# A change to a kernel

A Trainium2 kernel in raw Bass. Each change is traced through the code before it is run; then its result is given, and at the end why.

## The inputs

From the reference program:

~~~python
kernel_name = 'mk_gnn_resnorm_d4_gnn_r8_49c298'
~~~

The reference program's inputs, by name, type and shape:

~~~text
x: float32 [12500, 32]
src: int32 [412500]
dst: int32 [412500]
edge_attr_32: float32 [412500, 32]
edge_weight: float32 [412500]
L1_gnn_eps: float32 [5]
L1_gnn_W1: float32 [5, 32, 32]
L1_gnn_b1: float32 [5, 32]
L1_gnn_W2: float32 [5, 32, 32]
L1_gnn_b2: float32 [5, 32]
L2_gnn_weight: float32 [32, 32]
L3_gnn_w_src: float32 [32]
L3_gnn_w_tgt: float32 [32]
L3_gnn_gate_bias: float32 [1]
~~~

## The kernel

This version passes the check below. Parts that the changes do not touch are left out, as marked.

~~~python
from contextlib import ExitStack
import concourse.bass as bass
from concourse import mybir
F32 = mybir.dt.float32
BF16 = mybir.dt.bfloat16
I32 = mybir.dt.int32
ALU = mybir.AluOpType
ACT = mybir.ActivationFunctionType
X = mybir.AxisListType.X
P = 128
D = 32
G = 62
EC = P * G
HB = 98
NP = HB * P
BG = 14
BPC = HB // BG
ROWS = P * HB
REC = D + 1
WIN = 256
YA = D + 1
BANK = 512
EPS = 1e-5
TILE = 125
QUAD = 4
FILLS = 16
RUN = 8
class Chunk:
    def __init__(self, turn, slot):
        self.turn, self.slot = turn, slot
        self.number = 2 * turn + slot
class Block:
    def __init__(self, turn, place):
        self.turn, self.place = turn, place
        self.number = 14 * turn + place
        self.chunk = 2 * turn + place // BPC
        self.par = place // BPC
        self.b = place % BPC
        self.slot = place % 2
        self.h0 = BG * self.b
    def ahead(self, k):
        return Block(self.turn + (self.place + k) // 14, (self.place + k) % 14)
def build_program(nc, x, src, dst, edge_attr, edge_weight, eps, w1, b1, w2, b2, w_lin, w_src, w_tgt,
                  gate_bias, out):
    N = x.shape[0]
    E = src.shape[0]
    L = eps.shape[0]
    NCH = -(-E // EC)
    TURNS = NCH // 2
    BLOCKS = NCH * BPC
    FULL = (NCH - 1) * EC
    LAST_P = (E - FULL) // G
    LAST_G = (E - FULL) % G
    NT = NP + 2 * P
    QUADS = E // (QUAD * TILE)
    TILES = QUAD * QUADS
    REST = N - (P - 1) * HB
    assert NCH % 2 == 0 and x.shape[1] == D and 0 < REST <= HB
    assert 96 <= LAST_P < P - 1 and LAST_G > 0 and E % (QUAD * TILE) == 0
    slot_dram = [nc.dram_tensor(f"slot_table{c}", (ROWS + EC, REC), F32, kind="Internal").ap() for c in range(NCH)]
    row_dram = nc.dram_tensor("row_table", (NCH, 2, HB, P), BF16, kind="Internal").ap()
    w_dram = nc.dram_tensor("slot_weight", (NCH, P, HB), F32, kind="Internal").ap()
    x2p_dram = nc.dram_tensor("x2_parts", (NT, 3 * D), BF16, kind="Internal").ap()
    bp_dram = nc.dram_tensor("target_parts", (NT, 4), BF16, kind="Internal").ap()
    t_dram = nc.dram_tensor("node_table", (NT, D), F32, kind="Internal").ap()
    y_dram = nc.dram_tensor("gated_table", (NT, D + 2), F32, kind="Internal").ap()
    z_dram = nc.dram_tensor("sum_table", (NT, REC), F32, kind="Internal").ap()
    with ExitStack() as ctx:
        def sb(name, shape, dt=F32, scope=ctx):
            return scope.enter_context(nc.sbuf_tensor(name, shape, dt))
        def sem(name):
            return ctx.enter_context(nc.semaphore(name))
        banks = ctx.enter_context(nc.psum_tensor("banks", [P, 8, BANK], F32))
# ... lines 74 to 77 left out
        part_col = sb("part_col", [P, 3])
        iota_d = sb("iota_d", [P, WIN, 2], BF16)
        iota_r = sb("iota_r", [P, P, 2], BF16)
        zeros = sb("zeros", [P, BG * REC // 2])
        eps_col = sb("eps_col", [P, 1])
# ... lines 83 to 95 left out
        dl = sb("dl", [P, NCH, G], BF16, sort)
        iota_h = sb("iota_h", [P, HB, 2], BF16, sort)
        spread = sb("spread", [NCH, 1], F32, sort)
        below = sb("below", [P, P], BF16, sort)
        band = sb("band", [P, 2 * P], BF16, sort)
        earlier = sb("earlier", [P, G, P], BF16, sort)
# ... lines 102 to 123 left out
        before = sb("before", [P, 2, 31, HB, 2], BF16, sort)
# ... lines 125 to 132 left out
        hot_t = sb("hot_t", [P, 2, BG * P], BF16, mid)
        hot_d = sb("hot_d", [P, 2, BG // 2, WIN, 2], BF16, mid)
        msg = sb("msg", [P, 2, BG, 3 * D], BF16, mid)
        total = sb("total", [P, 2, BG, D], F32, mid)
# ... lines 137 to 146 left out
        hot_td = sb("hot_td", [P, 2, 2, BG * P], BF16, late)
        hot_d3 = sb("hot_d3", [P, 2, BG // 2, WIN, 2], BF16, late)
        hot_s = hot_d3[:, :, :, 0:P, :]
        total3 = sb("total3", [P, 2, BG, D], F32, late)
# ... lines 151 to 182 left out
        class GeneralRoom:
            def __init__(self, words):
                at = [0]
                def take(n, dt=F32):
                    at[0] += n
                    piece = words[0:TILE, at[0] - n:at[0]]
                    return piece if dt is F32 else piece.bitcast(dt)
                self.ends = take(2 * QUAD, I32).rearrange("p (a j) -> p a j", a=2)
                self.attr = take(QUAD * D).rearrange("p (j f) -> p j f", f=D)
                self.weight = take(QUAD)
                self.got, self.got2 = take(D + 2), take(D + 2)
                self.key, self.dump, self.count, self.logit, self.moved = (take(1), take(1), take(1), take(1),
                                                                           take(1))
                self.target = take(1, I32)
                self.wide, self.same, self.lower = take(TILE), take(TILE), take(TILE)
                self.msg, self.totals = take(REC), take(REC)
        gen = GeneralRoom(agg)
        room01 = NodeRoom(lo_bc, hot_d)
        room23 = NodeRoom(dl_bc, hot_d3)
        rooms = (room01, room01, room23, room23)
        grid = banks[:, :, :].rearrange("p c n -> p (c n)")[:, 0:HB * D].rearrange("p (b f) -> p b f", f=D)
        groups = [range(h, min(h + 4, HB)) for h in range(0, HB, 4)]
        made, numbered, edges_in, x_in, cleared = (sem("made"), sem("numbered"), sem("edges_in"),
                                                   sem("x_in"), sem("cleared"))
        lows_made, lows_turned, base_made, base_spread, digits_made = (
            sem("lows_made"), sem("lows_turned"), sem("base_made"), sem("base_spread"), sem("digits_made"))
        hot_h_made, grouped, group_copied, prefixed, prefix_copied = (
            sem("hot_h_made"), sem("grouped"), sem("group_copied"), sem("prefixed"), sem("prefix_copied"))
        ranked, moved_made, moved_done, lodl_made, rows_turned, rows_copied = (
            sem("ranked"), sem("moved_made"), sem("moved_done"), sem("lodl_made"), sem("rows_turned"),
            sem("rows_copied"))
        rows_out = [sem(f"rows_out{s}") for s in (0, 1)]
        recs_in = [sem(f"recs_in{s}") for s in (0, 1)]
        slots_zeroed = [sem(f"slots_zeroed{s}") for s in (0, 1)]
        scattered = [sem(f"scattered{s}") for s in (0, 1)]
        staged = sem("staged")
        worst_made, worst_summed, flagged = sem("worst_made"), sem("worst_summed"), sem("flagged")
        hot_t_made = [sem(f"hot_t_made{q}") for q in range(4)]
        hot_d_made = [sem(f"hot_d_made{q}") for q in range(4)]
        gathered = [sem(f"gathered{q}") for q in range(4)]
# ... lines 223 to 262 left out
        def wait_alone(eng, semaphore, value):
            eng.wait_ge(semaphore, value)
            eng.sem_inc(passed, 1)
        def chunks(eng, first=0):
            with eng.Fori(first, TURNS - 1) as i:
                for slot in (0, 1):
                    yield Chunk(i, slot), False
            for slot in (0, 1):
                yield Chunk(TURNS - 1, slot), slot == 1
        def sweep(eng):
            with eng.Fori(0, TURNS - 1) as i:
                for place in range(14):
                    yield Block(i, place), 14
            for place in range(14):
                yield Block(TURNS - 1, place), 13 - place
        def straight():
            for n in range(BLOCKS):
                yield Block(n // 14, n % 14), BLOCKS - 1 - n
        def window_base(eng, entry):
            reg = eng.alloc_register(nc.get_next_instruction_name() + "_base")
            eng.load([reg], windows[0:1, bass.ds(entry, 1)])
            return eng.snap(reg, donate=True, min_val=0, max_val=NP)
        def fast_or_general(eng, fast, general):
            eng.wait_ge(flagged, 1)
            irregular = eng.value_load(flag[0:1, 0:1], min_val=0, max_val=1)
            with eng.If(irregular < 1):
                fast()
            with eng.Else():
                general()
        def node_view(table, cols):
            return table[0:NP, cols].rearrange("(l h) f -> l h f", h=HB)
        row = lambda v: v.rearrange("(a n) -> a n", a=1)
        last_layer = L - 1
        general_tables = (x, t_dram[0:N, :], t_dram[0:N, :], y_dram[0:N, :])
        block = ctx.enter_context(nc.Block())
        @block.sync
        def _(sp):
# ... lines 300 to 311 left out
            def zero_slots(c):
                sp.dma_start(slot_dram[c.number][0:ROWS, :].rearrange(
                    "(p r) q -> p (r q)", p=P).rearrange("p (a w) -> p a w", a=BG),
                    zeros[:, :].unsqueeze(1).to_broadcast([P, BG, BG * REC // 2])
                ).then_inc(slots_zeroed[c.slot], 16)
            def load_recs(c):
                sp.dma_start(recs[:, c.slot, :, 0:D],
                             edge_attr[bass.ds(c.number * EC, EC), :].rearrange("(p g) f -> p g f", g=G)
                             ).then_inc(recs_in[c.slot], 16)
                sp.dma_start(w_now[:, c.slot, :],
                             edge_weight[bass.ds(c.number * EC, EC)].rearrange("(p g) -> p g", g=G)
                             ).then_inc(recs_in[c.slot], 16)
# ... lines 324 to 350 left out
            for number in range(2, NCH):
# ... lines 352 to 354 left out
                if number < NCH - 1:
                    load_recs(c)
                else:
                    load_last_recs(c)
            sp.wait_ge(nodes_zeroed, 32)
            def load_params(layer):
                room = rooms[layer]
                if layer == 1:
                    sp.wait_ge(params_cleared[1], 2)
                    for q in range(4):
# ... lines 365 to 367 left out
                        sp.dma_start(room.b1_col[d, :], b1[last_layer, :].rearrange("(n a) -> n a", a=1)
                                     ).then_inc(params_in[1], 16)
                    sp.dma_start(room.b2_all, b2[last_layer:last_layer + 1, :].to_broadcast([P, D])
                                 ).then_inc(params_in[1], 16)
                    sp.dma_start(room.scale, row(eps)[:, last_layer:last_layer + 1].to_broadcast([P, 1])
                                 ).then_inc(params_in[1], 16)
                if layer == 2:
                    sp.wait_ge(params_cleared[2], 1)
                    for q in range(4):
                        d = slice(q * D, (q + 1) * D)
                        sp.dma_start(room.wt[d, 0, d], w_lin).then_inc(params_in[2], 16)
                    sp.dma_start(room.vec_src, row(w_src).to_broadcast([P, D])).then_inc(params_in[2], 16)
                    sp.dma_start(room.vec_tgt, row(w_tgt).to_broadcast([P, D])).then_inc(params_in[2], 16)
                    sp.dma_start(room.bias, row(gate_bias).to_broadcast([P, 1])).then_inc(params_in[2], 16)
            def store_out():
                sp.wait_ge(ready[3], 1)
                sp.dma_start(out[0:(P - 1) * HB, :].rearrange("(l h) f -> l h f", h=HB), xs[0:P - 1, :, :]
                             ).then_inc(stored[3], 16)
                sp.dma_start(out[(P - 1) * HB:N, :].rearrange("(l h) f -> l h f", h=REST), xs[P - 1:P, 0:REST, :]
                             ).then_inc(stored[3], 16)
                sp.wait_ge(stored[3], 32)
            def load_dl(blk):
                sp.dma_start(dl_bc[:, blk.b, :],
                             row_dram[bass.ds(blk.chunk, 1), 1, blk.h0:blk.h0 + BG, :]
                             .rearrange("c h r -> c (h r)").to_broadcast([P, BG * P])
                             ).then_inc(dl_in[blk.b], 16)
            def load_lo3(blk):
                sp.dma_start(lo_bc3[:, blk.b, :],
                             row_dram[bass.ds(blk.chunk, 1), 0, blk.h0:blk.h0 + BG, :]
                             .rearrange("c h r -> c (h r)").to_broadcast([P, BG * P])
                             ).then_inc(lo_in[blk.b], 16)
            def load_chunk(q, chunk, par):
                base = window_base(sp, chunk + 1)
                if q == 0:
                    sp.dma_start(x_win[:, par, :, :], x2p_dram[bass.ds(base, WIN), :].rearrange(
                        "(a p) f -> p a f", p=P)).then_inc(chunk_in[0][par], 16)
                    sp.dma_start(w_chunk[:, par, :], w_dram[bass.ds(chunk, 1), :, :].rearrange(
                        "c p h -> (c p) h")).then_inc(chunk_in[0][par], 16)
                else:
                    with nc.allow_non_contiguous_dma(reason="rows of four"):
                        sp.dma_start(b_win[:, par, :, :], bp_dram[bass.ds(base, WIN), :].rearrange(
                            "(a p) f -> p a f", p=P)).then_inc(chunk_in[1][par], 16)
            def fast():
# ... lines 411 to 444 left out
            def load_tiles(layer):
                if layer == 0:
                    sp.sem_inc(quads_done, 1)
                with sp.Fori(0, QUADS) as t:
                    sp.wait_ge(quads_done, t + (QUADS * layer + 1))
                    edges = lambda v: v[bass.ds(t * (QUAD * TILE), QUAD * TILE)].rearrange("(p j) -> p j", j=QUAD)
                    sp.dma_start(gen.ends[:, 0, :], edges(src)).then_inc(ends_in[layer], 16)
                    sp.dma_start(gen.ends[:, 1, :], edges(dst)).then_inc(ends_in[layer], 16)
# ... lines 453 to 457 left out
            def general():
                for layer in range(4):
                    sp.dma_start(z_dram.rearrange("(p a) q -> p a q", p=P),
                                 zeros[:, 0:REC].unsqueeze(1).to_broadcast([P, NT // P, REC])).then_inc(z_zeroed, 16)
                    load_tiles(layer)
                    sp.wait_ge(tiles_done, layer + 1)
                    sp.dma_start(rooms[layer].hs, node_view(z_dram, slice(0, D))).then_inc(z_back, 16)
                    if layer == 2:
                        with nc.allow_non_contiguous_dma(reason="one word per node"):
                            sp.dma_start(deg[:, :].unsqueeze(2), node_view(z_dram, slice(D, D + 1))
                                         ).then_inc(z_back, 16)
                    load_params(layer)
# ... lines 470 to 474 left out
                    if layer == 2:
                        sp.dma_start(node_view(y_dram, slice(0, D)), room23.hs).then_inc(stored[2], 16)
                        with nc.allow_non_contiguous_dma(reason="one word per node"):
                            sp.dma_start(node_view(y_dram, slice(D, D + 1)), room23.a.unsqueeze(2)
                                         ).then_inc(stored[2], 16)
                            sp.dma_start(node_view(y_dram, slice(D + 1, D + 2)), room23.b.unsqueeze(2)
                                         ).then_inc(stored[2], 16)
                        sp.wait_ge(stored[2], 48)
# ... lines 483 to 485 left out
        def _(pool):
# ... lines 487 to 497 left out
            for tile, pattern, base, mult in (
                    (part_col[:, 0:1], [[0, 1]], 0, 1), (part_col[:, 1:2], [[0, 1]], 1, 1),
                    (part_col[:, 2:3], [[0, 1]], 1 + P, 1), (iota_h[:, :, :], [[1, HB], [0, 2]], 0, 0),
                    (iota_r[:, :, :], [[1, P], [0, 2]], 0, 0), (iota_d[:, :, :], [[1, WIN], [0, 2]], 1, 0), (edge_no[:, :], [[1, G]], 0, G)):
                pool.iota(tile, pattern=pattern, base=base, channel_multiplier=mult,
                          allow_small_or_imprecise_dtypes=True).then_inc(numbered, 1)
# ... lines 504 to 516 left out
            for number in range(NCH):
                scatter_chunk(Chunk(number // 2, number % 2), 4 if number == NCH - 1 else 2)
            for slot in (0, 1):
                pool.wait_ge(scattered[slot], 16 * G * TURNS)
            def fast():
                pool.wait_ge(flagged, 1)
            def general():
# ... lines 524 to 527 left out
                for layer in range(4):
                    table = general_tables[layer]
                    cols = table.shape[1]
                    half, past = layer // 2, 16 * QUADS * (layer % 2)
                    if layer:
                        pool.wait_ge(stored[layer - 1], 48 if layer == 3 else 16)
                    pool.wait_ge(z_zeroed, 16 * (layer + 1))
                    with pool.Fori(0, QUADS) as t:
                        wait_alone(pool, ends_in[layer], 32 * t + 32)
                        for j in range(QUAD):
                            near = 1 if layer == 2 else 0
                            pool.indirect_dma_start(
                                out=gen.got[:, 0:cols], out_offset=None, in_=table,
                                in_offset=bass.IndirectOffsetOnAxis(ap=gen.ends[:, near, j:j + 1], axis=0)
                            ).then_inc(rows_got[half][j], 16)
                            if layer == 3:
                                pool.indirect_dma_start(
# ... lines 545 to 548 left out
                            pool.indirect_dma_start(
                                out=z_dram, out_offset=bass.IndirectOffsetOnAxis(ap=gen.target, axis=0),
                                in_=gen.totals, in_offset=None, compute_op=ALU.add).then_inc(tile_out[half][j], 16)
                            wait_alone(pool, tile_out[half][j], 16 * t + (past + 16))
                        pool.sem_inc(quads_done, 1)
                    pool.sem_inc(tiles_done, 1)
            fast_or_general(pool, fast, general)
        across = lambda v: v.unsqueeze(2).to_broadcast([P, HB, D])
        along = lambda v: v.unsqueeze(1).to_broadcast([P, HB, D])
        @block.vector
        def _(dve):
            v = nc.vector
            v.memset(src_n[96:P, NCH - 1, :], 1 << 21)
            v.memset(zeros[:, :], 0.0)
            dve.drain().then_inc(cleared, 1)
            v.memset(xs[:, :, :], 0.0)
            v.memset(eps_col[:, :], EPS)
            v.memset(windows[:, :], NP)
            v.memset(most[:, :], 0.0)
            v.memset(band[:, :], 0.0)
            dve.drain().then_inc(cleared, 1)
            v.memset(band[:, P - 1:P], 1.0)
            dve.wait_ge(numbered, 10)
            v.tensor_copy(ident_bf[:, :], ident[:, :])
            v.tensor_tensor(stack[:, :], ident[:, 0:D], ident[:, D:2 * D], ALU.add)
            dve.drain()
            v.tensor_tensor(stack[:, :], stack[:, :], ident[:, 2 * D:3 * D], ALU.add)
            dve.wait_ge(edges_in, 16 * (7 + P - 1 - LAST_P))
            v.tensor_reduce(low[:, :], dst_n[:, :, :], X, ALU.min)
            v.tensor_reduce(high[:, :], dst_n[:, :, :], X, ALU.max)
            dve.drain().then_inc(lows_made, 1)
            v.tensor_scalar(digit[:, :, :], src_n[:, :, :], (1.0 + 2e-6) / HB, P - 0.7, ALU.mult, ALU.min)
            dve.drain()
            v.scalar_tensor_tensor(out=rest[:, :, :], in0=digit[:, :, :], scalar=-float(HB), in1=src_n[:, :, :],
                                   op0=ALU.mult, op1=ALU.add)
            dve.drain()
            v.tensor_scalar(under[:, :, :], rest[:, :, :], 0.0, None, ALU.is_lt)
            dve.drain()
            v.tensor_tensor(lo[:, :, :], digit[:, :, :], under[:, :, :], ALU.subtract)
            v.scalar_tensor_tensor(out=hi[:, :, :], in0=under[:, :, :], scalar=float(HB), in1=rest[:, :, :],
                                   op0=ALU.mult, op1=ALU.add)
            dve.wait_ge(lows_turned, 1)
            v.tensor_reduce(base_col[:, 0:1], banks[0:NCH, 1, 0:P], X, ALU.min)
            v.tensor_reduce(base_col[:, 1:2], banks[0:NCH, 2, 0:P], X, ALU.max)
            dve.drain()
            v.tensor_scalar(base_wide[:, :], ones[0:NCH, :], base_col[:, 0:1], None, ALU.mult)
            v.tensor_tensor(spread[:, :], base_col[:, 1:2], base_col[:, 0:1], ALU.subtract)
            dve.drain().then_inc(base_made, 1)
            v.tensor_scalar(spread[:, :], spread[:, :], WIN - 0.5, None, ALU.is_ge)
            dve.wait_ge(base_spread, 1)
            v.tensor_copy(base_all[:, :], banks[:, 3, 0:NCH])
            v.tensor_copy(windows[:, 1:1 + NCH], banks[0:1, 3, 0:NCH])
            dve.drain()
            v.scalar_tensor_tensor(out=dl[:, :, :], in0=dst_n[:, :, :], scalar=1.0,
                                   in1=base_all[:, :].unsqueeze(2).to_broadcast([P, NCH, G]),
                                   op0=ALU.add, op1=ALU.subtract)
            dve.drain()
            dve.sem_inc(before_used, 2)
            pairs = lambda tile, c: tile[:, bass.ds(c.number, 1), :].rearrange("p c (a t) -> p (c a) t", t=2)
            by_h = lambda t: t.unsqueeze(2).to_broadcast([P, 31, HB, 2])
            def make_hot_h(c):
                v.tensor_tensor(hot_h[:, c.slot], by_h(pairs(hi, c)),
                                iota_h[:, :, :].unsqueeze(1).to_broadcast([P, 31, HB, 2]), ALU.is_equal
                                ).then_inc(hot_h_made, 1)
            def rank_chunk(c):
                dve.wait_ge(prefix_copied, FILLS * c.number + FILLS + 4)
                mine = before[:, c.slot]
                v.tensor_tensor(mine, mine, hot_h[:, c.slot], ALU.mult)
                dve.wait_ge(moved_done, c.number + 1)
                v.tensor_tensor(moved[:, 0], hot_h[:, c.slot], by_h(pairs(lo, c)), ALU.mult)
                dve.drain()
                v.tensor_tensor(mine[:, :, 0:49, :], mine[:, :, 0:49, :], mine[:, :, 49:98, :], ALU.add)
                dve.drain()
                v.tensor_tensor(mine[:, :, 0:24, :], mine[:, :, 0:24, :], mine[:, :, 25:49, :], ALU.add)
                dve.drain()
                v.tensor_reduce(rank[:, :, :], mine[:, :, 0:25, :].rearrange("p a h t -> p a t h"), X, ALU.add)
                dve.drain().then_inc(before_used, 1)
                flat = rank[:, :, :].rearrange("p a t -> p (a t)")
                v.tensor_copy(rank_bf[:, :, :], rank[:, :, :])
                v.tensor_tensor(most[:, :], most[:, :], flat, ALU.max)
                v.scalar_tensor_tensor(out=spot[:, :], in0=flat, scalar=float(HB),
                                       in1=hi[:, bass.ds(c.number, 1), :].rearrange("p c g -> p (c g)"),
                                       op0=ALU.mult, op1=ALU.add)
                dve.drain()
                v.scalar_tensor_tensor(out=spill[:, :], in0=spot[:, :], scalar=float(ROWS), in1=edge_no[:, :],
                                       op0=ALU.is_ge, op1=ALU.mult)
                dve.drain()
                v.scalar_tensor_tensor(out=idx[:, bass.ds(c.number, 1), :].rearrange("p c g -> p (c g)"),
                                       in0=spot[:, :], scalar=float(ROWS), in1=spill[:, :], op0=ALU.min, op1=ALU.add
                                       ).then_inc(ranked, 1)
                v.tensor_tensor(hot_r[:, :, :, :], rank_bf[:, :, :].unsqueeze(2).to_broadcast([P, 31, P, 2]),
                                iota_r[:, :, :].unsqueeze(1).to_broadcast([P, 31, P, 2]), ALU.is_equal)
                v.tensor_tensor(moved[:, 1], hot_h[:, c.slot], by_h(pairs(dl, c)), ALU.mult)
                dve.drain().then_inc(moved_made, 1)
            make_hot_h(Chunk(0, 0))
            for c, last in chunks(dve):
                if not last:
                    make_hot_h(Chunk(c.turn + c.slot, 1 - c.slot))
                rank_chunk(c)
            v.tensor_reduce(worst[:, 0:1], most[:, :], X, ALU.max)
            dve.drain()
            v.tensor_scalar(worst[:, 0:1], worst[:, 0:1], P - 0.5, None, ALU.is_ge)
            dve.drain().then_inc(worst_made, 1)
            dve.wait_ge(worst_summed, 1)
            v.tensor_scalar(flag[:, 0:1], banks[0:1, 7, 0:1], 1.0, None, ALU.min)
            dve.drain().then_inc(flagged, 1)
            def split(parts_of, rest):
                for q in range(3):
                    v.tensor_copy(parts_of(q), rest)
                    dve.drain()
                    if q < 2:
                        v.tensor_tensor(rest, rest, parts_of(q), ALU.subtract)
                        dve.drain()
            def nodes(layer, sums, fast):
                room = rooms[layer]
                if layer == 1:
# ... lines 665 to 675 left out
                    for g, blocks in enumerate(groups):
                        dve.wait_ge(projected[1], g + 1)
                        n = len(blocks)
                        v.tensor_tensor(room.hs[:, blocks[0]:blocks[0] + n, :],
                                        room.b2_all.unsqueeze(1).to_broadcast([P, n, D]),
                                        banks[:, 4 + g % 4, 0:n * D].rearrange("p (b f) -> p b f", f=D), ALU.add
                                        ).then_inc(evacuated[1], 1)
# ... lines 683 to 725 left out
                if layer < 2 and fast:
# ... lines 727 to 729 left out
                    dve.drain()
                    split(lambda q: parts[:, :, q, :], room.hs)
                if layer == 2:
                    dve.wait_ge(params_in[2], 16 * 7)
# ... lines 734 to 742 left out
                    v.tensor_scalar(room.b, room.b, room.bias, None, ALU.add)
                    dve.drain()
                    if fast:
                        v.tensor_copy(room.b_left, room.b)
                        v.memset(room.b_parts, 0.0)
                        v.memset(agg3[:, :], 0.0)
                        dve.drain()
                        split(lambda q: parts3[:, :, q, 0:D], room.hs)
                        split(lambda q: parts3[:, :, q, D], room.a)
                        split(lambda q: room.b_parts[:, :, q], room.b_left)
                dve.drain().then_inc(ready[layer], 1)
            def make_hot_d(q, blk, hot):
                if q < 2:
                    dve.drain()
                dve.wait_ge(summed[q], blk.number + 1)
                half = BG // 2
                ids = lodl[:, bass.ds(blk.chunk, 1), HB + blk.h0:HB + blk.h0 + BG].rearrange(
                    "p c (a t) -> p (c a) t", t=2)
                v.tensor_tensor(hot[:, blk.slot], ids.unsqueeze(2).to_broadcast([P, half, WIN, 2]),
                                iota_d[:, :, :].unsqueeze(1).to_broadcast([P, half, WIN, 2]), ALU.is_equal
                                ).then_inc(hot_d_made[q], 1)
            def make_hot_t(q, blk):
                dve.drain()
                dve.wait_ge(lo_in[blk.b], 16 * blk.chunk + (16 + 16 * NCH * q))
                dve.wait_ge(gathered[q], blk.number + 1)
                v.tensor_scalar(hot_t[:, blk.slot, :], lo_bc[:, blk.b, :], part_col[:, 0:1], None, ALU.is_equal
                                ).then_inc(hot_t_made[q], 1)
            def make_hot_td(q, blk):
                dve.wait_ge(dl_in[blk.b], 16 * blk.chunk + (16 + 16 * NCH * (q - 2)))
                dve.wait_ge(gathered[q], blk.number + 1)
                for k in (0, 1):
                    v.tensor_scalar(hot_td[:, blk.slot, k, :], dl_bc[:, blk.b, :], part_col[:, 1 + k:2 + k], None,
                                    ALU.is_equal).then_inc(hot_t_made[q], 1)
            def add_sums(q, table, before_chunk, par, seen):
                dve.wait_ge(summed[q], seen)
                base = window_base(dve, before_chunk)
                dve.drain()
                nodes_of = table[0:3 * D, bass.ds(base, WIN)]
                v.tensor_tensor(nodes_of, nodes_of, banks[0:3 * D, 6 + par, 0:WIN], ALU.add).then_inc(added[q], 1)
            def start_sweep(q):
                if q != 2:
                    dve.sem_inc(added[q], 1)
            def sum_sources():
                start_sweep(0)
                first = Block(0, 0)
                make_hot_t(0, first)
                make_hot_t(0, first.ahead(1))
                for blk, more in sweep(dve):
                    if more >= 2:
                        make_hot_t(0, blk.ahead(2))
                    make_hot_d(0, blk, hot_d)
                    if blk.b == 1:
                        add_sums(0, agg, blk.chunk, 1 - blk.par, blk.number + 1)
                add_sums(0, agg, NCH, 1, BLOCKS + 2)
                dve.drain().then_inc(added[0], 1)
            def sum_edges():
                start_sweep(1)
                def take(blk):
                    dve.wait_ge(gathered[1], blk.number + 3)
                    dve.wait_ge(rec_back[blk.b], 16 * blk.chunk + 16)
                    v.tensor_tensor(total[:, blk.slot], banks[:, blk.slot, 0:BG * D].rearrange(
                        "p (g f) -> p g f", f=D), rec_in[:, blk.b, :, 0:D], ALU.add).then_inc(taken[1], 1)
                first = Block(0, 0)
                make_hot_t(1, first)
                make_hot_t(1, first.ahead(1))
                take(first)
                for blk, more in sweep(dve):
                    if more >= 1:
                        take(blk.ahead(1))
                    dve.wait_ge(first_made[1], blk.number + 1)
                    part = lambda q: msg[:, blk.slot, :, q * D:(q + 1) * D]
                    v.scalar_tensor_tensor(out=left[:, blk.slot], in0=total[:, blk.slot], scalar=0.0, in1=part(0),
                                           op0=ALU.max, op1=ALU.subtract).then_inc(rest_made[1], 1)
                    if more >= 2:
                        make_hot_t(1, blk.ahead(2))
                    make_hot_d(1, blk, hot_d)
                    if blk.b == 1:
                        add_sums(1, agg, blk.chunk, 1 - blk.par, blk.number + 1)
                    dve.wait_ge(second_made[1], blk.number + 1)
                    v.tensor_tensor(part(2), left[:, blk.slot], part(1), ALU.subtract).then_inc(msg_made[1], 1)
                add_sums(1, agg, NCH, 1, BLOCKS + 2)
                dve.drain().then_inc(added[1], 1)
            def sum_targets():
                def take(blk):
                    dve.wait_ge(gathered[2], blk.number + 3)
                    dve.wait_ge(chunk_in[0][blk.par], 32 * blk.turn + 32)
                    v.tensor_tensor(total3[:, blk.slot], banks[:, 7, 0:BG * D].rearrange("p (g f) -> p g f", f=D),
                                    w_chunk[:, blk.par, blk.h0:blk.h0 + BG].unsqueeze(2).to_broadcast([P, BG, D]),
                                    ALU.mult).then_inc(taken[2], 1)
                first = Block(0, 0)
# ... lines 833 to 853 left out
            def make_hot_s(blk):
                dve.wait_ge(summed[2], blk.number + 1)
                ids = lodl[:, bass.ds(blk.chunk, 1), blk.h0:blk.h0 + BG].rearrange("p c (a t) -> p (c a) t", t=2)
                v.tensor_tensor(hot_s[:, blk.slot], ids.unsqueeze(2).to_broadcast([P, BG // 2, P, 2]),
                                iota_r[:, :, :].unsqueeze(1).to_broadcast([P, BG // 2, P, 2]), ALU.is_equal
                                ).then_inc(hot_d_made[2], 1)
                v.tensor_scalar(msg_z[:, blk.slot, :, D],
                                lodl[:, bass.ds(blk.chunk, 1), HB + blk.h0:HB + blk.h0 + BG].rearrange(
                                    "p c g -> p (c g)"), 0.5, None, ALU.is_ge).then_inc(hot_d_made[2], 1)
            def sum_gated():
                start_sweep(3)
                def make_hots(blk):
                    dve.wait_ge(lo_in[blk.b], 16 * blk.chunk + (16 + 32 * NCH))
                    dve.wait_ge(gathered[3], blk.number + 1)
                    v.tensor_scalar(hot_t3[:, blk.slot, :], lo_bc3[:, blk.b, :], part_col[:, 0:1], None, ALU.is_equal
                                    ).then_inc(hot_t_made[3], 1)
                    make_hot_td(3, blk)
                def found(blk):
                    return banks[:, blk.slot, 0:BG * 36].rearrange("p (g f) -> p g f", f=36)
                def make_logits(blk):
                    dve.wait_ge(gathered[3], blk.number + 3)
                    v.tensor_reduce(logit[:, blk.slot, :], found(blk)[:, :, D:36], X, ALU.add
                                    ).then_inc(logits_made, 1)
                def take(blk):
                    dve.wait_ge(gated, blk.number + 1)
                    v.tensor_tensor(total3[:, blk.slot], found(blk)[:, :, 0:D],
                                    gate[:, blk.slot, :].unsqueeze(2).to_broadcast([P, BG, D]), ALU.mult
                                    ).then_inc(taken[3], 1)
                first = Block(0, 0)
# ... lines 883 to 889 left out
                for blk, more in sweep(dve):
                    if more >= 1:
                        take(blk.ahead(1))
                    dve.wait_ge(first_made[3], blk.number + 1)
                    part = lambda q: msg3[:, blk.slot, :, q * D:(q + 1) * D]
                    v.tensor_tensor(left3[:, blk.slot], total3[:, blk.slot], part(0), ALU.subtract
                                    ).then_inc(rest_made[3], 1)
# ... lines 897 to 907 left out
            def fast():
# ... lines 909 to 914 left out
                dve.drain()
                split(lambda q: parts[:, :, q, :], room01.hs)
                dve.drain().then_inc(parts_made, 1)
                sum_sources()
# ... lines 919 to 925 left out
            def general():
# ... lines 927 to 933 left out
                for layer in range(4):
                    half, past = layer // 2, 16 * QUADS * (layer % 2)
                    key = 0 if layer == 2 else 1
                    with dve.Fori(0, QUADS) as t:
                        for j in range(QUAD):
# ... lines 939 to 947 left out
                            dve.wait_ge(keys_turned, number + 1)
                            v.tensor_scalar(gen.same, banks[0:TILE, 0, 0:TILE], gen.key, None, ALU.is_equal)
                            dve.drain()
                            v.tensor_tensor(gen.wide, gen.same, gen.lower, ALU.mult)
# ... lines 952 to 956 left out
                            dve.drain()
                            dve.wait_ge(rows_got[half][j], 16 * t + (past + 16))
                            v.tensor_tensor(gen.target, gen.moved, gen.key, ALU.add)
                            if layer == 0:
# ... lines 961 to 990 left out
            def copy_prefixes(c):
                act.wait_ge(grouped, c.number + 1)
                s.copy(in_group[:, :], banks[:, 0, 0:HB]).then_inc(group_copied, 1)
                act.wait_ge(before_used, c.number + 1)
                for k in range(FILLS):
                    n = 2 if k < FILLS - 1 else 1
                    act.wait_ge(prefixed, FILLS * c.number + k + 1)
                    s.copy(before[:, c.slot, 2 * k:2 * k + n, :, :].rearrange("p a h t -> p a t h"),
                           banks[:, 1 + k % 4, 0:2 * n * HB].rearrange("p (a t h) -> p a t h", t=2, h=HB)
                           ).then_inc(prefix_copied, 1)
            def copy_moved(c):
                act.wait_ge(moved_done, c.number + 2)
                s.copy(lodl[:, bass.ds(c.number, 1), :].rearrange("p c h -> p (c h)"), banks[:, 5, 0:2 * HB]
                       ).then_inc(lodl_made, 1)
                act.wait_ge(rows_turned, c.number + 1)
                act.wait_ge(rows_out[c.slot], 16 * c.turn + 16)
                s.copy(rows_now[:, c.slot, :], banks[0:HB, 6, 0:2 * P]).then_inc(rows_copied, 1)
                act.wait_ge(rows_copied, c.number + 2)
                act.dma_start(row_dram[bass.ds(c.number, 1), :, :, :].rearrange("c q h r -> h (c q) r"),
                              rows_now[:, c.slot, :].rearrange("h (q r) -> h q r", q=2)
                              ).then_inc(rows_out[c.slot], 16)
# ... lines 1012 to 1018 left out
            def root(layer):
                act.wait_ge(centred[layer], 1)
                s.activation(stat[:, :], stat[:, :], ACT.Sqrt, bias=eps_col[:, :], scale=1.0 / D
                             ).then_inc(rooted[layer], 1)
            def nodes(layer):
                room = rooms[layer]
                def copy_rows(g):
                    act.wait_ge(inner_turned[layer], g + 1)
                    if layer == 2 and g >= 2:
                        act.wait_ge(projected[2], g - 1)
                    m = len(groups[g]) * D
                    s.copy(room.inner[0:m, g % 2, :], banks[0:m, g % 2, 0:P]).then_inc(inner_copied[layer], 1)
# ... lines 1031 to 1047 left out
            def load_lo(blk):
                act.dma_start(lo_bc[:, blk.b, :],
                              row_dram[bass.ds(blk.chunk, 1), 0, blk.h0:blk.h0 + BG, :]
                              .rearrange("c h r -> c (h r)").to_broadcast([P, BG * P])
                              ).then_inc(lo_in[blk.b], 16)
            def load_rec(blk):
                act.dma_start(rec_in[:, blk.b, :, :].rearrange("p g q -> p (g q)"),
                              slot_dram[blk.chunk][0:ROWS, :]
                              .rearrange("(p h) q -> p h q", h=HB)[:, blk.h0:blk.h0 + BG, :]
                              .rearrange("p g q -> p (g q)")).then_inc(rec_back[blk.b], 16)
            def sum_sources():
                first = Block(0, 0)
                for k in range(BPC):
                    load_lo(first.ahead(k))
                for blk, more in sweep(act):
                    act.wait_ge(gathered[0], blk.number + 3)
                    act.wait_ge(summed[0], blk.number + 1)
                    for j, n in ((0, 5), (1, 5), (2, 4)):
                        s.copy(msg[:, blk.slot, 5 * j:5 * j + n, :].rearrange("p g f -> p (g f)"),
                               banks[:, 3 * blk.slot + j, 0:3 * D * n]).then_inc(taken[0], 1)
                    if more >= BPC:
                        load_lo(blk.ahead(BPC))
            def sum_edges():
                def make_first(blk):
                    act.wait_ge(taken[1], blk.number + 1)
                    act.wait_ge(summed[1], blk.number + 1)
                    s.activation(msg[:, blk.slot, :, 0:D], total[:, blk.slot], ACT.Relu).then_inc(first_made[1], 1)
                def keep_weight(blk):
                    if blk.b == 0:
                        act.wait_ge(w_out[blk.par], 16 * blk.turn + 16)
                    s.copy(w_col[:, blk.par, blk.h0:blk.h0 + BG], rec_in[:, blk.b, :, D]).then_inc(w_copied, 1)
                    act.wait_ge(w_copied, blk.number + 1)
                    if blk.b == BPC - 1:
                        act.dma_start(w_dram[bass.ds(blk.chunk, 1), :, :].rearrange("c p h -> (c p) h"),
                                      w_col[:, blk.par, :]).then_inc(w_out[blk.par], 16)
                def load(blk):
                    if blk.b == 0:
                        act.wait_ge(scattered[blk.par], 16 * G * blk.turn + 16 * G)
                    load_rec(blk)
                    load_lo(blk)
                first = Block(0, 0)
                for k in range(BPC):
                    load(first.ahead(k))
                make_first(first)
                for blk, more in straight():
                    if more >= 1:
                        make_first(blk.ahead(1))
                    keep_weight(blk)
                    if more >= BPC:
                        load(blk.ahead(BPC))
                    act.wait_ge(rest_made[1], blk.number + 1)
                    s.copy(msg[:, blk.slot, :, D:2 * D], left[:, blk.slot]).then_inc(second_made[1], 1)
                for slot in (0, 1):
                    act.wait_ge(w_out[slot], 16 * (TURNS + 1))
            def sum_targets():
                def make_first(blk):
                    act.wait_ge(taken[2], blk.number + 1)
                    act.wait_ge(summed[2], blk.number + 1)
                    s.copy(msg_z[:, blk.slot, :, 0:D], total3[:, blk.slot]).then_inc(first_made[2], 1)
                make_first(Block(0, 0))
                for blk, more in sweep(act):
                    if more >= 1:
                        make_first(blk.ahead(1))
                    act.wait_ge(rest_made[2], blk.number + 1)
                    s.copy(msg_z[:, blk.slot, :, D + 1:2 * D + 1], left3[:, blk.slot]).then_inc(second_made[2], 1)
            def sum_gated():
                def make_gate(blk):
                    act.wait_ge(logits_made, blk.number + 1)
                    s.activation(gate[:, blk.slot, :], logit[:, blk.slot, :], ACT.Sigmoid).then_inc(gated, 1)
                def make_first(blk):
                    act.wait_ge(taken[3], blk.number + 1)
                    act.wait_ge(summed[3], blk.number + 1)
                    s.copy(msg3[:, blk.slot, :, 0:D], total3[:, blk.slot]).then_inc(first_made[3], 1)
# ... lines 1121 to 1144 left out
            def general():
                for layer in range(4):
                    if layer == 3:
                        with act.Fori(0, TILES) as t:
                            act.wait_ge(gate_in, t + 1)
                            s.activation(gen.logit, gen.logit, ACT.Sigmoid).then_inc(gate_out, 1)
                    nodes(layer)
# ... lines 1152 to 1165 left out
            def group_of(tile, g):
                return tile[:, g // 2, :, g % 2]
# ... lines 1168 to 1205 left out
            def turn_sums(q, table):
                pe.wait_ge(added[q], NCH + 3)
                by_block = table[:, 0:NP].rearrange("k (l h) -> k h l", h=HB)
                for h in range(HB):
                    mm = t.matmul(grid[:, h, :], by_block[:, h, :], stack[:, :], start=True, stop=True)
                mm.then_inc(turned[q], 1)
# ... lines 1212 to 1221 left out
                def turn(g):
                    blocks = groups[g]
                    t.transpose(banks[0:len(blocks) * D, g % 2, 0:P],
                                room.hs[:, blocks[0]:blocks[-1] + 1, :].rearrange("p b f -> p (b f)"),
                                ident[:, :]).then_inc(inner_turned[layer], 1)
                def project(g):
                    if layer == 1:
                        pe.wait_ge(rectified, g + 1)
                    if g >= 4:
                        pe.wait_ge(evacuated[layer], g - 3)
                    rows = room.inner2 if layer == 1 else room.inner
                    m = len(groups[g]) * D
                    t.matmul(banks[:, 4 + g % 4, 0:m], rows[0:m, g % 2, :],
                             room.wt[0:m, 1 if layer == 1 else 0, 0:m], start=True, stop=True
                             ).then_inc(projected[layer], 1)
# ... lines 1237 to 1252 left out
            def start_sums(q):
                t.matmul(banks[0:3 * D, 7, 0:WIN], null[0:1, 0:3 * D], null[0:1, 0:WIN], start=True, stop=True
                         ).then_inc(summed[q], 2)
            def slots_of(blk, g):
                return slice(g * P, (g + 1) * P)
            def sum_block(q, blk, rows, hot):
                pe.wait_ge(hot_d_made[q], blk.number + 1)
                if blk.b == 0:
                    pe.wait_ge(added[q], blk.chunk + 1)
                for g in range(BG):
                    mm = t.matmul(banks[0:3 * D, 6 + blk.par, 0:WIN], rows[:, blk.slot, g, :],
                                  hot[:, blk.slot, g // 2, :, g % 2],
                                  start=(blk.b == 0 and g == 0), stop=(blk.b == BPC - 1 and g == BG - 1))
                mm.then_inc(summed[q], 1)
            def sum_sources():
                def gather(blk):
                    pe.wait_ge(hot_t_made[0], blk.number + 1)
                    for g in range(BG):
                        mm = t.matmul(banks[:, 3 * blk.slot + g // 5, 3 * D * (g % 5):3 * D * (g % 5 + 1)],
                                      hot_t[:, blk.slot, slots_of(blk, g)],
                                      parts[:, blk.h0 + g, :, :].rearrange("p q f -> p (q f)"), start=True, stop=True)
                    mm.then_inc(gathered[0], 1)
# ... lines 1275 to 1282 left out
            def sum_edges():
                def gather(blk):
                    pe.wait_ge(hot_t_made[1], blk.number + 1)
                    for g in range(BG):
                        for q in range(3):
                            mm = t.matmul(banks[:, blk.slot, D * g:D * g + D], hot_t[:, blk.slot, slots_of(blk, g)],
                                          parts[:, blk.h0 + g, q, :], start=(q == 0), stop=(q == 2))
                    mm.then_inc(gathered[1], 1)
                first = Block(0, 0)
                gather(first)
                gather(first.ahead(1))
                for blk, more in sweep(pe):
                    if more >= 2:
                        pe.wait_ge(taken[1], blk.number + 1)
                        gather(blk.ahead(2))
                    pe.wait_ge(msg_made[1], blk.number + 1)
                    sum_block(1, blk, msg, hot_d)
# ... lines 1300 to 1304 left out
                def gather(blk):
                    pe.wait_ge(hot_t_made[2], 2 * blk.number + 2)
                    pe.wait_ge(chunk_in[0][blk.par], 32 * blk.turn + 32)
                    for g in range(BG):
                        for k in (0, 1):
                            for q in range(3):
                                mm = t.matmul(banks[:, 7, D * g:D * g + D], hot_td[:, blk.slot, k, slots_of(blk, g)],
                                              x_win[:, blk.par, k, q * D:(q + 1) * D], start=(k == 0 and q == 0),
                                              stop=(k == 1 and q == 2))
                    mm.then_inc(gathered[2], 1)
                def scatter(blk):
                    pe.wait_ge(hot_d_made[2], 2 * blk.number + 2)
                    pe.wait_ge(msg_made[2], blk.number + 1)
                    for g in range(BG):
                        at = REC * g
                        for first, end, cols in ((0, D + 1, D + 1), (D + 1, 2 * D + 1, D), (2 * D + 1, 3 * D + 1, D)):
                            mm = t.matmul(banks[:, blk.b, at:at + cols], hot_s[:, blk.slot, g // 2, :, g % 2],
                                          msg_z[:, blk.slot, g, first:end], start=False, stop=False,
                                          skip_group_check=True)
                    mm.then_inc(summed[2], 1)
# ... lines 1325 to 1334 left out
                def gather(blk):
                    pe.wait_ge(hot_t_made[3], 3 * blk.number + 3)
                    pe.wait_ge(chunk_in[1][blk.par], 16 * blk.turn + 16)
                    for g in range(BG):
                        at = 36 * g
                        for q in range(3):
                            t.matmul(banks[:, blk.slot, at:at + YA], hot_t3[:, blk.slot, slots_of(blk, g)],
                                     parts3[:, blk.h0 + g, q, :], start=(q == 0), stop=(q == 2))
                        for k in (0, 1):
                            mm = t.matmul(banks[:, blk.slot, at + YA:at + 36], hot_td[:, blk.slot, k, slots_of(blk, g)],
                                          b_win[:, blk.par, k, 0:3], start=(k == 0), stop=(k == 1))
                    mm.then_inc(gathered[3], 1)
# ... lines 1347 to 1374 left out
            def general():
                for layer in range(4):
                    with pe.Fori(0, TILES) as i:
                        number = i + TILES * layer
                        pe.wait_ge(keys_made, number + 1)
                        t.matmul(banks[0:TILE, 0, 0:TILE], gen.wide, ident[0:TILE, 0:TILE], start=True, stop=True
                                 ).then_inc(keys_turned, 1)
                        pe.wait_ge(same_made, number + 1)
                        t.matmul(banks[0:TILE, 1, 0:REC], gen.same, gen.msg, start=True, stop=True
                                 ).then_inc(tile_sum, 1)
                    if layer in (1, 2):
                        nodes(layer)
            fast_or_general(pe, fast, general)
_INS = ["x", "src", "dst", "edge_attr_32", "edge_weight", "L1_gnn_eps", "L1_gnn_W1", "L1_gnn_b1",
        "L1_gnn_W2", "L1_gnn_b2", "L2_gnn_weight", "L3_gnn_w_src", "L3_gnn_w_tgt", "L3_gnn_gate_bias"]
def kernel(**inputs):
# ... lines 1391 to 1395 left out
    for name in _INS:
        a = np.ascontiguousarray(inputs[name])
        arrays[name] = a
        args.append(nc.dram_tensor(name, a.shape, mybir.dt.from_np(a.dtype), kind="ExternalInput").ap())
    n, d = inputs["x"].shape
    args.append(nc.dram_tensor("out", (n, d), F32, kind="ExternalOutput").ap())
# ... lines 1402 to 1405 left out
~~~

## The check

Each version is built for the chip and then run in the instruction-level simulator with its race detector on. The run must end, and the outputs must be finite and agree with the reference within bounds. A version can fail by a data race, a semaphore race, a deadlock, NaN or inf, wrong values, a read of memory that it has not written, or a refusal by the build. The simulator fills memory that was never written with NaN and refuses most reads of bytes that still belong to an earlier tile.

## Change 1, to the kernel above

~~~diff
--- before.py
+++ after.py
@@ -201,6 +201,9 @@
         room23 = NodeRoom(dl_bc, hot_d3)
         rooms = (room01, room01, room23, room23)
         grid = banks[:, :, :].rearrange("p c n -> p (c n)")[:, 0:HB * D].rearrange("p (b f) -> p b f", f=D)
+        far = lambda bank, first, n: banks[:, bank, first:first + n].bitcast(BF16).rearrange(
+            "p (h t) -> p h t", t=2)
+        far_h, far_r, far_d = far(6, 256, HB), far(6, 256 + HB, P), far(7, 256, WIN)
         groups = [range(h, min(h + 4, HB)) for h in range(0, HB, 4)]
         made, numbered, edges_in, x_in, cleared = (sem("made"), sem("numbered"), sem("edges_in"),
                                                    sem("x_in"), sem("cleared"))
@@ -569,6 +572,10 @@
             dve.drain().then_inc(cleared, 1)
             v.memset(band[:, P - 1:P], 1.0)
             dve.wait_ge(numbered, 10)
+            v.tensor_copy(banks[:, 6, 256:256 + HB], iota_h[:, :, :].rearrange("p h t -> p (h t)").bitcast(F32))
+            v.tensor_copy(banks[:, 6, 256 + HB:256 + HB + P],
+                          iota_r[:, :, :].rearrange("p h t -> p (h t)").bitcast(F32))
+            v.tensor_copy(banks[:, 7, 256:256 + WIN], iota_d[:, :, :].rearrange("p h t -> p (h t)").bitcast(F32))
             v.tensor_copy(ident_bf[:, :], ident[:, :])
             v.tensor_tensor(stack[:, :], ident[:, 0:D], ident[:, D:2 * D], ALU.add)
             dve.drain()
@@ -608,7 +615,7 @@
             by_h = lambda t: t.unsqueeze(2).to_broadcast([P, 31, HB, 2])
             def make_hot_h(c):
                 v.tensor_tensor(hot_h[:, c.slot], by_h(pairs(hi, c)),
-                                iota_h[:, :, :].unsqueeze(1).to_broadcast([P, 31, HB, 2]), ALU.is_equal
+                                far_h.unsqueeze(1).to_broadcast([P, 31, HB, 2]), ALU.is_equal
                                 ).then_inc(hot_h_made, 1)
             def rank_chunk(c):
                 dve.wait_ge(prefix_copied, FILLS * c.number + FILLS + 4)
@@ -637,7 +644,7 @@
                                        in0=spot[:, :], scalar=float(ROWS), in1=spill[:, :], op0=ALU.min, op1=ALU.add
                                        ).then_inc(ranked, 1)
                 v.tensor_tensor(hot_r[:, :, :, :], rank_bf[:, :, :].unsqueeze(2).to_broadcast([P, 31, P, 2]),
-                                iota_r[:, :, :].unsqueeze(1).to_broadcast([P, 31, P, 2]), ALU.is_equal)
+                                far_r.unsqueeze(1).to_broadcast([P, 31, P, 2]), ALU.is_equal)
                 v.tensor_tensor(moved[:, 1], hot_h[:, c.slot], by_h(pairs(dl, c)), ALU.mult)
                 dve.drain().then_inc(moved_made, 1)
             make_hot_h(Chunk(0, 0))
@@ -758,8 +765,9 @@
                 half = BG // 2
                 ids = lodl[:, bass.ds(blk.chunk, 1), HB + blk.h0:HB + blk.h0 + BG].rearrange(
                     "p c (a t) -> p (c a) t", t=2)
+                steps = far_d if q < 2 else iota_d[:, :, :]
                 v.tensor_tensor(hot[:, blk.slot], ids.unsqueeze(2).to_broadcast([P, half, WIN, 2]),
-                                iota_d[:, :, :].unsqueeze(1).to_broadcast([P, half, WIN, 2]), ALU.is_equal
+                                steps.unsqueeze(1).to_broadcast([P, half, WIN, 2]), ALU.is_equal
                                 ).then_inc(hot_d_made[q], 1)
             def make_hot_t(q, blk):
                 dve.drain()
~~~

### Trace

1. The hunks, in order.
- Hunk 1 defines three bf16 views of the PSUM tensor `banks`: `far_h` on bank 6, words 256 onward for `HB`; `far_r` on bank 6, words `256 + HB` onward for `P`; `far_d` on bank 7, words 256 onward for `WIN`.
- Hunk 2 adds three VectorE `tensor_copy` writes, after `dve.wait_ge(numbered, 10)`, from `iota_h`, `iota_r`, `iota_d` bitcast to F32 into those ranges. None carries a `then_inc`.
- Hunk 3: `make_hot_h` reads `far_h` in place of `iota_h`.
- Hunk 4: the `hot_r` compare in `rank_chunk` reads `far_r` in place of `iota_r`.
- Hunk 5: `make_hot_d` reads `far_d` for `q < 2`, and `iota_d` otherwise.
- No semaphore is added, removed or recounted. SBUF use is unchanged.

2. Shapes and bounds. `HB` = 98, `P` = 128, `WIN` = 256, `BANK` = 512. `far_h` is bank 6 words 256..353, `far_r` is 354..481, `far_d` is bank 7 words 256..511. All end inside their bank. `iota_h` is [128, 98, 2] bf16, which is 196 halves or 98 words, equal to the destination. Likewise 128 and 256 words for the other two. The views bitcast back to 196, 256 and 512 bf16 and rearrange to [128, 98, 2], [128, 128, 2], [128, 256, 2], the shapes they replace.

3. Legality. The Trainium skill, page "PSUM — Partial Sum Buffer", states that VectorE writes PSUM in 4-byte dtypes, reads any dtype at element alignment, and takes at most one tensor input from PSUM. The three writes are F32. In the three compares the first input (`hi`, `rank_bf`, `lodl`) is read from SBUF: `lodl` is the destination of a copy out of `banks`, and `hi` and `rank_bf` are not views of `banks` in any printed line. One PSUM input each, so the operands are legal.

4. Bit fidelity of the copy. Each word holds the same bf16 twice (pattern `[0, 2]`). For value 0 the word is 0. For value 1 it is 0x3F803F80, and for 256 it is 0x43804380. All are zero or normal finite floats, so an fp32-to-fp32 copy keeps them.

5. Writer before the copies. The iotas come from the Pool loop with `.then_inc(numbered, 1)`. Seven are printed and the wait is for 10; the other three increments stand in the left-out lines around 487 to 516. The copies stand directly after `dve.wait_ge(numbered, 10)`, which is the only wait on `numbered` before `make_hot_h` first read `iota_h`. They are therefore behind Pool's writes.

6. Copies before their first read on the same engine. The `dve.drain()` after `v.tensor_tensor(stack[:, :], ident[:, 0:D], ...)` completes them long before `make_hot_h(Chunk(0, 0))`. Read-after-write on VectorE is closed by that drain.

7. Do the bytes of `far_h` and `far_r` survive the sort phase? The printed use of bank 6 there is `s.copy(rows_now[:, c.slot, :], banks[0:HB, 6, 0:2 * P])`, words 0..255. That stops one word short of 256. The PE writer of that range is left out (`move`). A `first_mm` clears bits, not data, so the tables would keep their values. The bytes do not overlap.

8. Does the bank overlap? The same PSUM page states that two different engines on one bank and 32-partition quadrant at once collide, read against read included, and also on disjoint columns. `far_h` and `far_r` are read on all 128 partitions of bank 6. ScalarE reads partitions 0..97 of bank 6, which is all four quadrants. The question is whether a semaphore separates the two.

9. The waits on each side. ScalarE's bank-6 read for chunk c waits on `rows_turned >= c.number + 1` and `rows_out[c.slot]`, and increments `rows_copied`. The printed wait on `rows_copied` is ScalarE's own. VectorE's sort loop waits only on `prefix_copied` and `moved_done`. `make_hot_h` has no wait at all.

10. The loop by hand. VectorE order: `make_hot_h(0)`, `make_hot_h(1)`, `rank_chunk(0)`, `make_hot_h(2)`, `rank_chunk(1)`, and so on.
- `rank_chunk(0)` waits `prefix_copied >= 20` and `moved_done >= 1`, reads `far_r`, and ends in `dve.drain().then_inc(moved_made, 1)`.
- `copy_moved(0)` waits `moved_done >= 2`, which marks chunk 0's move, the consumer of `moved` from `rank_chunk(0)`. It then copies bank 5 into `lodl`, waits `rows_turned >= 1`, and reads bank 6.
- So chunk 0's traffic on bank 6 starts only after `moved_made` reaches 1.
- The next VectorE instruction after that increment is `make_hot_h(2)`, reading `far_h` in bank 6 over 31 × 98 × 2 = 6076 elements per partition with no wait. It is followed by `rank_chunk(1)`, waiting `prefix_copied >= 36` and `moved_done >= 2`. `moved_done >= 2` precedes the bank-6 read of `copy_moved(0)`, since ScalarE waits on that same value first. It does not follow it.
- `prefix_copied >= 36` is met by ScalarE's `copy_prefixes(1)`. Whether that stands before or after `copy_moved(0)` on ScalarE's queue is in left-out lines 1012 to 1018. In either case it comes after `make_hot_h(2)` in VectorE's order and cannot hold it back.
- In the other direction, nothing printed in `copy_moved` waits on `hot_h_made`. Its waits on `moved_done >= 2` and `rows_turned >= 1` come from PE lines that are left out.
- A middle trip repeats this: `make_hot_h(c + 2)` and the `far_r` read of `rank_chunk(c + 1)` fall in the window of chunk c's turn and copy on bank 6.
- On the last trip `make_hot_h` is skipped, and the `far_r` read remains beside the previous chunk's copy.
On the printed lines VectorE's reads of bank 6 are unordered against ScalarE's read and the PE write feeding it.

11. Bank 7 in the sweeps. For `q = 0`, `make_hot_d(0, blk, hot_d)` waits `summed[0] >= blk.number + 1` and reads `far_d`. `start_sums` adds 2, so block n's compare waits only for the sum of block n − 2. For n = 8 (`par` = 1) it waits for block 6, while PE's `sum_block` for block 7 writes `banks[0:3 * D, 6 + blk.par, 0:WIN]`, bank 7, partitions 0..95. That matmul waits `hot_d_made >= 8`, given by the compare of block 7, so it is released just before VectorE's compare for block 8. Columns 0..255 against 256..511 are disjoint, the bank and three quadrants are shared, and both lines are printed. No wait separates them.

12. Survival of `far_d`. `turn_sums` writes `grid`, 98 × 32 = 3136 words, ending at word 63 of bank 6. `project` writes `banks[:, 4 + g % 4, 0:m]` with m ≤ 128. The q = 2 gather writes bank 7 words 0..447, which is past 256, but `q >= 2` reads `iota_d`. The values would stay right for sweeps 0 and 1.

13. Weighing. Shapes, dtypes, bounds and values hold, so a refusal by the build or wrong numbers is not expected first. The fault is a PSUM bank conflict on disjoint columns. It is met first in the sort phase on bank 6, VectorE's wait-free `far_h` read against the turn and copy of rows, with part of the PE side left out. It is met again, on fully printed lines, on bank 7 in `sum_sources` from block 8 on the fast path. The forecast is a data race reported as a bank conflict.

Verdict before the run: it fails with a data race (chance of passing: 12 in 100).

### Result

The version failed with a data race.

~~~text
PsumBankConflict: PSUM bank conflict (core 0): PE WRITE(banks) and the earlier DVE READ(banks) both use PSUM bank 6, partitions 0-31, and nothing orders them: the earlier instruction is DVE instruction #44 and engine PE is only synchronized with DVE instructions through #43.
Prior Instruction I-11822 : DVE TensorTensor out=[dt.bfloat16@hot_h_set:[[12152, 128], [1, 6076]]] in=[dt.bfloat16@hi_set:R[DVE_tmp_11831][[3224, 128], [2, 31], [0, 98], [1, 2]], dt.bfloat16@banks_set+6656:[[8192, 128], [0, 31], [1, 196]]] op=AluOpType.is_equal  update:S[hot_h_made]++1
Current Instruction I-20651 :  PE Matmult out=[dt.float32@banks_set+3072:[[4096, 98], [1, 128]]] in=[dt.bfloat16@ident_bf_set:[[128, 128], [1, 128]], dt.bfloat16@lodl_set:R[PE_tmp_20649][[10192, 128], [1, 98]]] start_tensor_calc=True stop_tensor_calc=True tile_size=(128, 128) tile_position=(0, 0) 
~~~

## Trying a fix

Steps 8 to 10 found it: DVE instruction #44, I-11822, is the `far_h` compare (`banks_set+6656`), and PE, synchronized through #43, writes bank 6, partitions 0-31, in I-20651 from `lodl`. Step 11 found the same slip for `far_d`; both need banks that PE leaves alone.

~~~diff
--- before.py
+++ after.py
@@ -204,5 +204,5 @@
         far = lambda bank, first, n: banks[:, bank, first:first + n].bitcast(BF16).rearrange(
             "p (h t) -> p h t", t=2)
-        far_h, far_r, far_d = far(6, 256, HB), far(6, 256 + HB, P), far(7, 256, WIN)
+        far_h, far_r, far_d = far(7, 256, HB), far(7, 256 + HB, P), far(4, 0, WIN)
         groups = [range(h, min(h + 4, HB)) for h in range(0, HB, 4)]
         made, numbered, edges_in, x_in, cleared = (sem("made"), sem("numbered"), sem("edges_in"),
@@ -573,8 +573,7 @@
             v.memset(band[:, P - 1:P], 1.0)
             dve.wait_ge(numbered, 10)
-            v.tensor_copy(banks[:, 6, 256:256 + HB], iota_h[:, :, :].rearrange("p h t -> p (h t)").bitcast(F32))
-            v.tensor_copy(banks[:, 6, 256 + HB:256 + HB + P],
+            v.tensor_copy(banks[:, 7, 256:256 + HB], iota_h[:, :, :].rearrange("p h t -> p (h t)").bitcast(F32))
+            v.tensor_copy(banks[:, 7, 256 + HB:256 + HB + P],
                           iota_r[:, :, :].rearrange("p h t -> p (h t)").bitcast(F32))
-            v.tensor_copy(banks[:, 7, 256:256 + WIN], iota_d[:, :, :].rearrange("p h t -> p (h t)").bitcast(F32))
             v.tensor_copy(ident_bf[:, :], ident[:, :])
             v.tensor_tensor(stack[:, :], ident[:, 0:D], ident[:, D:2 * D], ALU.add)
@@ -766,5 +765,5 @@
                 ids = lodl[:, bass.ds(blk.chunk, 1), HB + blk.h0:HB + blk.h0 + BG].rearrange(
                     "p c (a t) -> p (c a) t", t=2)
-                steps = far_d if q < 2 else iota_d[:, :, :]
+                steps = far_d if q == 1 else iota_d[:, :, :]
                 v.tensor_tensor(hot[:, blk.slot], ids.unsqueeze(2).to_broadcast([P, half, WIN, 2]),
                                 steps.unsqueeze(1).to_broadcast([P, half, WIN, 2]), ALU.is_equal
@@ -806,4 +805,5 @@
             def sum_edges():
                 start_sweep(1)
+                v.tensor_copy(banks[:, 4, 0:WIN], iota_d[:, :, :].rearrange("p h t -> p (h t)").bitcast(F32))
                 def take(blk):
                     dve.wait_ge(gathered[1], blk.number + 3)
~~~

The printed sort leaves bank 7 alone until the worst sum, likely behind `worst_made`. Sweep 0 uses all eight banks, so it reads `iota_d` again; sweep 1 uses banks 0, 1, 6 and 7, so bank 4 is free, filled after `nodes` and drained before use. `added[1]` orders the next grid write behind its reads. No count changes. The risk is a left-out use of bank 7 in the sort or bank 4 around `nodes(0)`, which seems small. Chance of passing: 83 in 100.

The patched version passed the check.

The run confirms that no conflict is left on the tables' banks in the simulator; the patched version was not run on a chip. The patch cures the fault and adds no wait. It gives up `far_d` in sweep 0, which reads `iota_d` again. Its place "after `nodes`", and the sort's freedom on bank 7, rest on left-out lines. Banks 2 and 3 are as free in the printed sweep 1. The move of `far_d` is not proven alone.

## Why change 1 failed

The rule is in the message and in the Trainium skill, page "PSUM — Partial Sum Buffer": two engines on one bank and quadrant collide even on disjoint columns, raising an error and corrupting reads. By that page the two accesses would collide on the chip when they overlap in time (not run). Before the change the compare read `iota_h` in SBUF and never touched the bank, so it needed no wait.

The trace in hindsight. Step 10 decided it, with the rule from step 8: after the `moved_made` increment, `make_hot_h` reads `far_h` with no wait.

The PE partner rested on left-out lines (steps 7, 10). The message settles it as a matmul from `lodl`, while the printed pairing with ScalarE's read was not the one reported. Step 10's remark on the last trip depends on ScalarE's order, which is left out, so it stays unproven. Step 11's bank 7 conflict was never reached: the first run stopped in the sort, and the patched version no longer has that read. Step 13 says that this conflict stands on fully printed lines, which is not so: `make_hot_d` and `sum_block` are printed, but PE's loop that calls `sum_block` in sweep 0 is left out. The recounted ranges in steps 2 and 12 hold.

To carry over. When a constant table moves from SBUF into spare columns of a PSUM bank, list every other engine's access to that bank during each phase in which the table is written or read, and find a semaphore ordering each pair. Disjoint columns do not separate them; a different bank or quadrant does.
